# A change to a kernel

A Trainium2 kernel in raw Bass. Each change is traced through the code before it is run; then its result is given, and at the end why.

## The reference

~~~python
import numpy as np
import jax
import jax.numpy as jnp
def _softmax(x, axis=-1):
    return jax.nn.softmax(x, axis=axis)
def _gelu(x):
    return jax.nn.gelu(x, approximate=True)
def _silu(x):
    return jax.nn.silu(x)
def _sigmoid(x):
    return jax.nn.sigmoid(x)
def _layernorm(x, axis=-1, eps=1e-05):
    m = jnp.mean(x, axis=axis, keepdims=True)
    v = jnp.var(x, axis=axis, keepdims=True)
    return (x - m) / jnp.sqrt(v + eps)
def _scatter_add(tgt, idx, src, axis=0):
    return tgt.at[idx].add(src)
def _segment_sum(src, seg, n):
    return jax.ops.segment_sum(src, seg, n)
kernel_name = 'mk_adj_preln_d1_adj_r2_3937d6'
def setup_inputs(seed: int=0):
    np.random.seed(seed)
    _w = jnp.asarray
    def _rec_inputs():
        import jax
        import jax.numpy as jnp
        _gk = jax.random.key(seed)
        x = 7.22e-05 + 1 * jax.random.normal(jax.random.fold_in(_gk, 1), (8, 2048, 128), jnp.float32)
        _a = jax.random.bernoulli(jax.random.fold_in(_gk, 2), 0.000976562, (2048, 2048))
        _a = jnp.logical_or(_a, jnp.swapaxes(_a, -1, -2))
        _a = jnp.logical_or(_a, jnp.eye(2048, dtype=bool))
        _af = _a.astype(jnp.float32)
        _af = _af * jax.random.uniform(jax.random.fold_in(_gk, 3), (2048, 2048), jnp.float32, 0.05, 0.119748)
        adj = _af
        return (x, adj)
    x, adj = _rec_inputs()
    def _L0_gnn_setup():
        import jax, jax.numpy as jnp
        import numpy as np
        B, N, F_IN, F_OUT = (8, 2048, 128, 128)
        key = jax.random.key(seed)
        k1, k2, k3 = jax.random.split(key, 3)
        H = jax.random.normal(k1, (B, N, F_IN), dtype=jnp.float32)
        W = jax.random.normal(k2, (F_IN, F_OUT), dtype=jnp.float32) * (1.0 / np.sqrt(F_IN))
        A = jax.random.normal(k3, (N, N), dtype=jnp.float32) * (1.414 * np.sqrt(2.0 / (N + N)))
        return {'H': H, 'W': W, 'A': A}
    _L0_gnn_all = _L0_gnn_setup()
    _L0_gnn_in = {k: v for k, v in _L0_gnn_all.items() if k in ('W',)}
    del _L0_gnn_all
    return {'x': x, 'adj': adj, 'L0_gnn_W': _L0_gnn_in['W']}
def reference(x, adj, L0_gnn_W):
    import jax
    import jax.numpy as jnp
    def _L0_gnn_ref(H, W, A):
        import jax, jax.numpy as jnp
        import numpy as np
        B, N, F_IN, F_OUT = (8, 2048, 128, 128)
        HW = jnp.einsum('bnf,fo->bno', H, W)
        A_norm = jax.nn.relu((A + A.T) * 0.5)
        D = jnp.sum(A_norm, axis=1)
        D_safe = jnp.where(D > 0, D, 1.0)
        d_inv_sqrt = jnp.where(D > 0, D_safe ** (-0.5), 0.0)
        DAD = d_inv_sqrt[:, None] * A_norm * d_inv_sqrt[None, :]
        L_norm = jnp.eye(N, dtype=H.dtype) - DAD
        out = jnp.einsum('nm,bmo->bno', L_norm, HW)
        return jax.nn.relu(out)
    h = jnp.maximum(_layernorm(x, axis=-1), 0.0)
    x = x + _L0_gnn_ref(h, L0_gnn_W, adj)
    return x
_drawn_inputs = setup_inputs
def setup_inputs(seed=0):
    import zlib
    import numpy as np
    out = dict(_drawn_inputs(seed))
    spreads = {}
    factors = {}
    for name, (base, spread) in spreads.items():
        noise = np.random.default_rng([zlib.crc32(name.encode()), seed]).standard_normal(out[name].shape)
        drawn = base * np.exp(spread * noise) if base else spread * noise
        out[name] = jnp.asarray(drawn.astype(out[name].dtype))
    for name, factor in factors.items():
        out[name] = (out[name] * factor).astype(out[name].dtype)
    return out
~~~

## The kernel

This version passes the check below. Parts that the changes do not touch are left out, as marked.

~~~python
from contextlib import ExitStack
import concourse.bass as bass
from concourse import mybir
from concourse.alu_op_type import AluOpType as ALU
F32 = mybir.dt.float32
F16 = mybir.dt.float16
U32 = mybir.dt.uint32
ACT = mybir.ActivationFunctionType
AX_X = mybir.AxisListType.X
P = 128
GRP = 4
WIDE = GRP * P
EPS = 1e-5
H_SCALE = 2.0 ** 10
W_SCALE = 2.0 ** 10
G_SCALE = 2.0 ** -16
L_EXP = 11
DVE_MIRRORS = [(1, 3), (1, 3), (1, 3), (1, 3), (1, 3), (1, 3)]
LN_BATCH = 2
LN_SLOTS = 4
LN_OPS = 5
LN_RING = 3
STAT_AHEAD = 11
LN_STEP = 1
SPARES = 2
LEAD = 6
PAIR = 2
IDLE_TURNS = (6, 8)
W_AT = (7, 10)
ADD_AT = (9, 12)
STORE_AT = (11, 14)
FIRST_W_AT = (3, 6)
FORM_AT = (1, 3, 5)
FORM_HI = (2, 4, 6)
FORM_LO = (3, 5, 7)
FORM_OUT = (5, 7, 9)
CHAIN_HI = (3, 4, 5)
CHAIN_LO = (4, 5, 6)
PAIR_AT = (4, 5)
SUM_AT = (2, 5, 6)
W_PART_AT = ((4, 3), (6, 3), (7, 4), (8, 4))
ACCS = 6
SUMS = 3
POOL_UNITS = (4, 6)
EARLY_LO = {6: [4, 5]}
DSV_AT = (9, 12)
LATE_H = -0.5
H_EARLY = [-8, -7, -6, -6, -5, -5, LATE_H, LATE_H]
FORM_SLOTS = 4
PLAIN_ACCS = 4
def gnn_layer(nc, x, adj, w, out):
    B, N, F = x.shape
    T = N // P
    G = T // GRP
    QUARTERS = B // PAIR
    UNITS = T // PAIR
    HALF = T // 2
    PLAIN = QUARTERS * G // 2
    SLOTS = T * PLAIN
    PLAIN_TILES = PLAIN * PAIR
    TILES = 2 * PLAIN_TILES
    STEPS = T * G // 2
    PIECES = G * T
    T3_FROM = PIECES - HALF
    ORDER = [1, 2, 6, 3, 5, 7, 4]
    PARTS = QUARTERS * len(ORDER)
    assert (QUARTERS, F, w.shape[1]) == (4, P, P)
    RSTD_SCALE = H_SCALE * F ** 0.5
# ... lines 69 to 72 left out
    def by_dve(s, k):
        p = pairs.index(s)
        return sum(len(ks) for ks in DVE_MIRRORS[:p]) + DVE_MIRRORS[p].index(k) + 1
    def by_act(s, k):
        p = pairs.index(s)
        return sum(GRP - len(ks) for ks in DVE_MIRRORS[:p]) + [c for c in range(GRP) if c not in DVE_MIRRORS[p]].index(k) + 1
    mirrors_at = {s: [p for p in pairs if done[p] == s] for s in range(len(steps))}
    FRONT = len(steps)
    x_step = [0, 0, 0, 0, 1, 1, 2, 2]
    stat_slot = [-10, -10, -10, -10, -9, -9, -8, -8]
    h_slot = H_EARLY
    h_slot += [13, 15, 18, 20, 23, 25, 28, 31]
    h_slot += [T * 2 + 1 + 4 * k for k in range(UNITS)] + [T * 4 + 1 + 4 * k for k in range(UNITS)]
    stat_slot += [max(h_slot[UNITS + k - k % LN_BATCH] - STAT_AHEAD, 0) + k % LN_BATCH for k in range(3 * UNITS)]
    pair_slot = {stat_slot[u]: u // LN_BATCH for u in range(UNITS + LN_BATCH - 1, QUARTERS * UNITS, LN_BATCH)}
    form_slot = [33 + 10 * i for i in range(HALF)]
    first_pair_slot = [T * (PLAIN - 1) + 2, T * (PLAIN - 1) + 7]
    h_at, stat_at = {}, {}
    for u in range(QUARTERS * UNITS):
        h_at.setdefault(h_slot[u], []).append(u)
        stat_at.setdefault(stat_slot[u], []).append(u)
    assert [u for slot in sorted(h_at) for u in h_at[slot]] == list(range(QUARTERS * UNITS))
    assert [u for slot in sorted(stat_at) for u in stat_at[slot]] == list(range(QUARTERS * UNITS))
    def tile_of(e):
        if e < PLAIN_TILES:
            s, b = e // PAIR, e % PAIR
            return PAIR * (s // 2) + b, s % 2
        q, c = (e - PLAIN_TILES) // 4, (e - PLAIN_TILES) % 4
        b, j = [(0, 0), (0, 1), (1, 1), (1, 0)][c]
        return PAIR * q + b, 2 + j
# ... lines 103 to 106 left out
    t_forms = nc.dram_tensor("t_forms", (3, HALF, P, 2 * WIDE), F16, kind="Internal").ap()
    with ExitStack() as ctx:
        def sb(name, shape, dt=F32):
            return ctx.enter_context(nc.sbuf_tensor(name, shape, dt))
        def sem(name):
            return ctx.enter_context(nc.semaphore(name))
        S = sb("S", [P, T, N])
        L16 = S[:].bitcast(F16)
        hbuf = sb("hbuf", [P, QUARTERS * UNITS, 2, WIDE], F16)
# ... lines 116 to 138 left out
        ps = ctx.enter_context(nc.psum_tensor("ps", [P, 8, WIDE], F32))
        p1_v, w_u = (work[:, i, :] for i in (2, 3))
        pair_buf = work[:, 0:2, :]
        def summed(q, k):
            return ps[:, part_bank(q, k), :]
        T_BANK, XN_BANK = 4, 5
        def x_buf(u, b0=0, b1=GRP):
            home = hbuf[:, u + 2 * UNITS if u < 2 * UNITS else u].rearrange("p c w -> p (c w)").bitcast(F32)
            return home[:, b0 * P:b1 * P]
        def xn_buf(u, b0=0, b1=GRP):
            return x_buf(u, b0, b1) if u < UNITS else ps[:, XN_BANK, b0 * P:b1 * P]
        def piece_of(t):
            if t < STEPS:
                return t % T, t // T
            if t >= T3_FROM:
                return t - T3_FROM, 3
            i, r = (t - STEPS) // 3, (t - STEPS) % 3
            return [(i, 2), (i + HALF, 2), (i + HALF, 3)][r]
        def upper(t):
            mt, g = piece_of(t)
            return L16[:, mt, (2 * g + 1) * WIDE:(2 * g + 2) * WIDE]
        def l_hi(t):
            return spare[:, t, :] if t < SPARES else upper(t - SPARES)
        def l_lo(t):
            mt, g = piece_of(t)
            return L16[:, mt, 2 * g * WIDE:(2 * g + 1) * WIDE]
        def s_piece(t):
            mt, g = piece_of(t)
            return S[:, mt, g * WIDE:(g + 1) * WIDE]
        def chain_of(name, i):
            return T3_FROM + i if name == "T3" else STEPS + 3 * i + ["B11", "B21", "B22"].index(name)
        def back_lo(f, i):
            return l_lo([T, 0, T + HALF][f] + i)
        def back_hi(f, i):
            if f == 2 and i >= HALF - SPARES:
                return upper(HALF + i)
            return upper([T, 0, T + HALF][f] + i)
        def b_operand(k, i):
            if k in (4, 5, 6):
                f = {5: 0, 6: 1, 4: 2}[k]
                return back_hi(f, i), back_lo(f, i)
            t = chain_of({1: "B11", 2: "B21", 3: "B22", 7: "T3"}[k], i)
            return l_hi(t), l_lo(t)
# ... lines 182 to 193 left out
        def a_operand(q, k, i):
            if k in (1, 2, 4):
                at = {1: 0, 2: 2, 4: 3}[k] * P
                return [hbuf[:, q * UNITS + i, part, at:at + P] for part in range(2)]
            a, c = {7: (0, 0), 5: (0, 1), 3: (1, 0), 6: (1, 1)}[k]
            return [a_home(q, a, part, i // 2)[:, i % 2, c * P:(c + 1) * P] for part in range(2)]
# ... lines 200 to 259 left out
        rstd_ready = sem("rstd_ready")
        xn2_ready = sem("xn2_ready")
        sum_ready = sem("sum_ready")
        prod_scaled = sem("prod_scaled")
        def wait_x(eng, u):
            if u < 2 * UNITS:
                eng.wait_ge(x_in[u], 16 * PAIR)
            else:
                eng.wait_ge(x2_in[u % 4], 16 * PAIR * ((u - 2 * UNITS) // 4 + 1))
        def wait_xn(eng, u):
            if u < UNITS:
                eng.wait_ge(xn_ready, u + 1)
            else:
                eng.wait_ge(xn2_ready, u - UNITS + 1)
        def wait_h_lo(eng, count):
            first, last = POOL_UNITS
            if first < count <= last:
                eng.wait_ge(h_lo_pool, count - first)
            else:
                eng.wait_ge(h_lo_ready, count if count <= first else count - (last - first))
        def acc_bank(e):
            if e < PLAIN_TILES:
                return e % PLAIN_ACCS
            q, c = (e - PLAIN_TILES) // 4, (e - PLAIN_TILES) % 4
            return part_bank(q, [2, 3, 7, 4][c])
        def part_at(q, k):
            return len(ORDER) * q + ORDER.index(k)
        def part_bank(q, k):
            return part_at(q, k) % ACCS
        def wait_sum(eng, e):
            if e < PLAIN_TILES:
                eng.wait_ge(acc_done, e + 1)
            else:
                q, c = (e - PLAIN_TILES) // 4, (e - PLAIN_TILES) % 4
                eng.wait_ge([c11_ready, c12_ready, c22_ready, c21_ready][c], q + 1)
        def wait_spilled(eng):
            for s in t_out:
                eng.wait_ge(s, 16 * 3 * HALF // FORM_SLOTS)
        def pair_in(r):
            q, k = r // len(ORDER), r % len(ORDER)
            if k < 2:
                return q * (UNITS // 2) + 2 + k
            return (q + 1) * (UNITS // 2) + PAIR_AT.index(k) if k in PAIR_AT and q + 1 < QUARTERS else None
        def w_at(r, i):
            q, k = r // len(ORDER), r % len(ORDER)
            if r == 0 and i in FIRST_W_AT:
                return [PLAIN_TILES - 2 + FIRST_W_AT.index(i)]
            if r == PARTS - 1 and i == HALF - 1:
                return [TILES - 2]
            tiles = [PLAIN_TILES + 4 * q + W_PART_AT.index((k, i))] if (k, i) in W_PART_AT else []
            if q and (k + len(ORDER), i) in W_PART_AT:
                tiles.append(PLAIN_TILES + 4 * (q - 1) + W_PART_AT.index((k + len(ORDER), i)))
            return tiles
        def taken_in(r):
            q, k = r // len(ORDER), r % len(ORDER)
            e = PLAIN_TILES + 4 * q
            if r == 1:
                return [e - 2, e - 1]
            if r == PARTS - 1:
                return [e + 1]
            return [e] if k == 5 else [e - 3 + k] if q and k < 3 else []
        def dsv_slot(e):
            g = tile_of(e)[1]
            return g % 2, g + 1
        block = ctx.enter_context(nc.Block())
        @block.sync
        def _(sp):
            def load_x(u):
                done = x_in[u] if u < 2 * UNITS else x2_in[u % 4]
                for i in range(PAIR):
                    sp.dma_start(x_buf(u, PAIR * i, PAIR * (i + 1)).rearrange("p (b f) -> p b f", b=PAIR),
                                 x_v[u // UNITS, u % UNITS, i]).then_inc(done, 16)
            def load_sums(e):
                b, g = tile_of(e)
                sp.dma_start(sums[:, e % SUMS, :].rearrange("p (i f) -> p i f", i=GRP),
                             x_rows[b, g]).then_inc(sums_in[e % SUMS], 16)
            def store_sums(e):
                b, g = tile_of(e)
                sp.wait_ge(sum_ready, e + 1)
                sp.dma_start(out_rows[b, g],
                             sums[:, e % SUMS, :].rearrange("p (i f) -> p i f", i=GRP)).then_inc(out_done[e % SUMS], 16)
            def load_adj(i, j):
                whole = (i, j) != steps[-1]
                for k0, done in [(0, adj_in[i][j])] if whole else [(0, adj_in[i][j]), (GRP // 2, adj_half)]:
                    k1 = GRP if whole else k0 + GRP // 2
                    sp.dma_start(S[:, GRP * i + k0:GRP * i + k1, j * WIDE:(j + 1) * WIDE],
                                 adj_v[i][:, k0:k1, j * WIDE:(j + 1) * WIDE]).then_inc(done, 16)
            sp.dma_start(w_raw, w).then_inc(w_in, 16)
            for s, (i, j) in enumerate(steps):
                load_adj(i, j)
                if i < j:
                    load_adj(j, i)
                for u in range(UNITS):
                    if x_step[u] == s:
                        load_x(u)
            for u in range(UNITS, 2 * UNITS):
                load_x(u)
            for e in range(SUMS):
                load_sums(e)
            def reload_x(k):
                sp.wait_ge(h_hi_ready, k + 1)
                wait_h_lo(sp, k + 1)
                if k >= 4:
                    sp.wait_ge(x2_in[k % 4], 16 * PAIR * (k // 4))
                load_x(2 * UNITS + k)
            def spill_form(n):
                sp.wait_ge(t_hi_ready, n + 1)
                sp.wait_ge(t_lo_ready, n + 1)
                sp.dma_start(t_forms[n % 3, n // 3], form16[:, n % FORM_SLOTS, :]).then_inc(t_out[n % FORM_SLOTS], 16)
            def reload_form(f):
                wait_spilled(sp)
                mt, g = piece_of([T, 0, T + HALF][f])
                lo, hi = slice(2 * g * WIDE, (2 * g + 1) * WIDE), slice((2 * g + 1) * WIDE, (2 * g + 2) * WIDE)
                back = t_forms[f].rearrange("i p (h c) -> h p i c", h=2)
                own = HALF - SPARES if f == 2 else HALF
                sp.dma_start(L16[:, mt:mt + own, hi], back[0, :, 0:own]).then_inc(t_in[f], 16)
                if own < HALF:
                    sp.dma_start(L16[:, T - SPARES:T, WIDE:2 * WIDE], back[0, :, own:HALF]).then_inc(t_in[f], 16)
                sp.dma_start(L16[:, mt:mt + HALF, lo], back[1]).then_inc(t_in[f], 16)
            def result(e):
                store_sums(e)
                if e + SUMS < TILES:
                    sp.wait_ge(out_done[e % SUMS], 16 * (e // SUMS + 1))
                    load_sums(e + SUMS)
            for k in range(UNITS):
                reload_x(k)
            for tau in range(SLOTS):
# ... lines 387 to 391 left out
                for i in range(HALF):
                    for f in range(3):
                        if form_slot[i] + FORM_OUT[f] == tau:
                            spill_form(3 * i + f)
            sp.wait_ge(acc_done, PLAIN_TILES - PAIR)
            reload_form(1)
            sp.wait_ge(acc_done, PLAIN_TILES)
# ... lines 399 to 405 left out
        def _(pool):
            nc.gpsimd.memset(ident[:], 0.0).then_inc(ident_zero, 1)
            nc.gpsimd.memset(mhalf[:], -0.5).then_inc(ident_zero, 1)
            pool.wait_ge(ident_zero, 2)
            nc.gpsimd.affine_select(out=ident[:], in_=ident[:], compare_op=ALU.not_equal, fill=1.0, base=0,
                                    pattern=[[-1, P]], channel_multiplier=1).then_inc(ident_ready, 1)
            def normalise(first):
                k = first // LN_BATCH
                slot = first % LN_SLOTS
                neg_mean, v, y, t = (lnt[:, k % LN_RING, i, :] for i in range(4))
                mean_e, m2_e, mean_o, m2_o = (stats[:, slot:slot + LN_BATCH, :, i].rearrange("p u b -> p (u b)")
                                              for i in (1, 2, 4, 5))
                at = LN_OPS * k
                pool.wait_ge(stats_ready, first + LN_BATCH)
                if first >= UNITS + LN_RING * LN_BATCH:
                    pool.wait_ge(xn2_ready, first - (LN_RING - 1) * LN_BATCH - UNITS)
                nc.gpsimd.tensor_tensor(t, mean_e, mean_o, ALU.subtract).then_inc(ln_halves, 1)
                nc.gpsimd.tensor_tensor(neg_mean, mean_e, mean_o, ALU.add).then_inc(ln_halves, 1)
                nc.gpsimd.tensor_tensor(v, m2_e, m2_o, ALU.add).then_inc(ln_halves, 1)
                pool.wait_ge(ln_halves, 6 * k + 1)
                nc.gpsimd.tensor_tensor(t, t, t, ALU.mult).then_inc(ln_halves, 1)
                pool.wait_ge(ln_halves, 6 * k + 2)
                nc.gpsimd.tensor_scalar(neg_mean, neg_mean, -0.5, 0.0, ALU.mult, ALU.add).then_inc(ln_halves, 1)
                pool.wait_ge(ln_halves, 6 * k + 4)
                nc.gpsimd.tensor_scalar(t, t, 0.25 * F, EPS * F, ALU.mult, ALU.add).then_inc(ln_halves, 1)
                pool.wait_ge(ln_halves, 6 * k + 6)
                nc.gpsimd.tensor_tensor(v, v, t, ALU.add).then_inc(ln_v_ready, 1)
                pool.wait_ge(ln_v_ready, k + 1)
                nc.gpsimd.tensor_tensor(y, v, mhalf[:], ALU.pow).then_inc(ln_chain, 1)
                pool.wait_ge(ln_chain, at + 1)
                nc.gpsimd.tensor_tensor(t, v, y, ALU.mult).then_inc(ln_chain, 1)
                pool.wait_ge(ln_chain, at + 2)
                nc.gpsimd.tensor_tensor(t, t, y, ALU.mult).then_inc(ln_chain, 1)
                pool.wait_ge(ln_chain, at + 3)
                nc.gpsimd.tensor_scalar(t, t, -0.5 * RSTD_SCALE, 1.5 * RSTD_SCALE, ALU.mult, ALU.add).then_inc(ln_chain, 1)
                pool.wait_ge(ln_chain, at + 4)
                nc.gpsimd.tensor_tensor(y, y, t, ALU.mult).then_inc(ln_chain, 1)
                pool.wait_ge(ln_chain, at + 5)
                if first >= UNITS:
                    nc.gpsimd.tensor_tensor(neg_mean, neg_mean, y, ALU.mult).then_inc(rstd_ready, 1)
                    return
                for u in range(first, first + LN_BATCH):
                    for b in range(GRP):
                        c = (u - first) * GRP + b
                        last = nc.gpsimd.tensor_scalar(xn_buf(u, b, b + 1), x_buf(u, b, b + 1), neg_mean[:, c:c + 1],
                                                       y[:, c:c + 1], ALU.add, ALU.mult)
                    last.then_inc(xn_raw if POOL_UNITS[0] <= u < POOL_UNITS[1] else xn_ready, 1)
                    if not POOL_UNITS[0] <= u < POOL_UNITS[1]:
                        continue
                    pool.wait_ge(xn_raw, u - POOL_UNITS[0] + 1)
                    nc.gpsimd.tensor_scalar(xn_buf(u), xn_buf(u), 0.0, None, ALU.max).then_inc(xn_ready, 1)
            def scale_rows(g):
                if g >= 2:
                    pool.wait_ge(prod_taken, PLAIN_TILES - PAIR * (4 - g) + PAIR)
                nc.gpsimd.tensor_tensor(
                    dsv[:, g % 2, :].rearrange("p (i f) -> p i f", i=GRP),
                    svec[:].unsqueeze(1).to_broadcast([P, GRP, P]),
                    dpos[:, GRP * g:GRP * (g + 1)].unsqueeze(2).to_broadcast([P, GRP, P]),
                    ALU.mult).then_inc(dsv_ready, 1)
            def add_x(e):
                pool.wait_ge(prod_taken, e + 1)
                pool.wait_ge(sums_in[e % SUMS], 16 * (e // SUMS + 1))
                nc.gpsimd.tensor_tensor(sums[:, e % SUMS, :], res[:, e % 2, :], sums[:, e % SUMS, :],
                                        ALU.add).then_inc(sum_ready, 1)
            def split_h_lo(u):
                pool.wait_ge(h_hi_ready, u + 1)
                nc.gpsimd.tensor_tensor(hbuf[:, u, 1, :], xn_buf(u), hbuf[:, u, 0, :], ALU.subtract).then_inc(h_lo_pool, 1)
            for u in range(0, UNITS, LN_BATCH):
                normalise(u)
                for v in EARLY_LO.get(u, []):
                    split_h_lo(v)
            for tau in range(SLOTS):
                if tau in DSV_AT:
                    if tau == DSV_AT[0]:
                        pool.wait_ge(d_ready, 2)
                    scale_rows(DSV_AT.index(tau))
                if tau - LN_STEP in pair_slot:
# ... lines 483 to 491 left out
        def _(act):
            act.wait_ge(ident_ready, 1)
            nc.scalar.activation(gmax[:, 3:4], ident[:, 0:1], ACT.Sqrt)
            def relu_s(s, k):
                i, j = steps[s]
                n = GRP * j + k
                act.wait_ge(a_added, GRP * s + k + 1)
                piece = S[:, n, i * WIDE:(i + 1) * WIDE]
                nc.scalar.activation(piece, piece, ACT.Relu, accum_out=deg_part[:, n, i:i + 1]).then_inc(s_ready, 1)
            def take_mirror(s, k):
                i, j = steps[s]
                r = GRP * i + k
                act.wait_ge(m_turned, GRP * pairs.index(s) + k + 1)
                nc.scalar.activation(S[:, r, j * WIDE:(j + 1) * WIDE], ps[:, 4 + k, :], ACT.Copy,
                                     accum_out=deg_part[:, r, j:j + 1]).then_inc(m_taken_act, 1)
            def normalise(u):
                k = u // LN_BATCH
                neg_mean, y = (lnt[:, k % LN_RING, i, :] for i in (0, 2))
                act.wait_ge(rstd_ready, k - UNITS // LN_BATCH + 1)
                if u > UNITS:
                    wait_h_lo(act, u)
                for b in range(GRP):
                    c = u % LN_BATCH * GRP + b
                    last = nc.scalar.activation(xn_buf(u, b, b + 1), x_buf(u, b, b + 1), ACT.Relu,
                                                bias=neg_mean[:, c:c + 1], scale=y[:, c:c + 1])
                last.then_inc(xn2_ready, 1)
            def split_h_hi(u):
                wait_xn(act, u)
                nc.scalar.activation(hbuf[:, u, 0, :], xn_buf(u), ACT.Relu).then_inc(h_hi_ready, 1)
            def split_l_hi(t):
                if t >= SPARES:
                    act.wait_ge(l_lo_ready, t - SPARES + 1)
                mt, g = piece_of(t)
                if mt // GRP == g:
                    act.wait_ge(s_diag, mt + 1)
                if t >= T3_FROM:
                    act.wait_ge(t3_ready, t - T3_FROM + 1)
                    nc.scalar.activation(l_hi(t), s_piece(t), ACT.Copy).then_inc(l_hi_ready, 1)
                else:
                    nc.scalar.activation(l_hi(t), s_piece(t), ACT.Copy, scale=dneg[:, mt:mt + 1]).then_inc(l_hi_ready, 1)
            def scale_b12(i):
                b12 = s_piece(chain_of("T3", i))
                nc.scalar.activation(b12, b12, ACT.Copy, scale=dneg[:, i:i + 1]).then_inc(b12_ready, 1)
            def split_t_hi(n):
                act.wait_ge(t_ready, n + 1)
                if n >= FORM_SLOTS:
                    act.wait_ge(t_out[n % FORM_SLOTS], 16 * (n // FORM_SLOTS))
                nc.scalar.activation(form16[:, n % FORM_SLOTS, 0:WIDE], ps[:, T_BANK, :], ACT.Copy).then_inc(t_hi_ready, 1)
            def split_pair_hi(n):
                q, p = n // (UNITS // 2), n % (UNITS // 2)
                act.wait_ge(s_chain, 5 * (n + 1))
                if q:
                    act.wait_ge(part_done, part_at(q - 1, 3) + 1)
                else:
                    act.wait_ge(acc_done, PLAIN_TILES - PAIR)
                for a in range(2):
                    last = nc.scalar.activation(a_home(q, a, 0, p), pair_buf[:, :, 2 * a * P:2 * (a + 1) * P], ACT.Copy)
                last.then_inc(s_hi_ready, 1)
            def copy_p1(q):
                act.wait_ge(part_done, len(ORDER) * q + 1)
                if q:
                    act.wait_ge(c22_ready, q)
                else:
                    wait_spilled(act)
                nc.scalar.activation(p1_v, summed(q, 1), ACT.Copy).then_inc(p1_copied, 1)
            def split_g_hi(e):
                wait_sum(act, e)
                if e >= 2:
                    act.wait_ge(prod_done, e - 1)
                nc.scalar.activation(g16[:, e % 2, 0, :], ps[:, acc_bank(e), :], ACT.Copy,
                                     scale=G_SCALE).then_inc(g_hi_ready, 1)
            for s in range(len(steps)):
                for k in range(GRP):
                    relu_s(s, k)
                    for p in mirrors_at[s]:
                        if k not in DVE_MIRRORS[pairs.index(p)]:
                            take_mirror(p, k)
                for u in h_at.get(s - FRONT, []):
                    split_h_hi(u)
            act.wait_ge(deg_safe, 1)
            nc.scalar.activation(deg[:, 1, :], dsafe[:], ACT.Sqrt).then_inc(deg_root, 1)
            for u in h_at.get(LATE_H, []):
                split_h_hi(u)
            act.wait_ge(d_ready, 1)
            for t in range(LEAD):
                split_l_hi(t)
            for tau in range(SLOTS):
                s = tau // T
                if s and tau % T < PAIR:
                    split_g_hi(PAIR * (s - 1) + tau % T)
                if tau + LEAD < STEPS:
                    split_l_hi(tau + LEAD)
                for u in h_at.get(tau, []):
                    if u >= UNITS:
                        normalise(u)
                    split_h_hi(u)
                for i in range(HALF):
                    if form_slot[i] == tau:
                        scale_b12(i)
                    for f in range(3):
                        if form_slot[i] + FORM_HI[f] == tau:
# ... lines 593 to 617 left out
        def _(dve):
            def statistics(u):
                wait_x(dve, u)
                if u >= LN_SLOTS:
                    dve.wait_ge(ln_v_ready, (u - LN_SLOTS) // LN_BATCH + 1)
                for b in range(GRP):
                    last = nc.vector.bn_stats(stats[:, u % LN_SLOTS, b, :], x_buf(u, b, b + 1))
                last.then_inc(stats_ready, 1)
            def split_h_lo(u):
                dve.wait_ge(h_hi_ready, u + 1)
                nc.vector.scalar_tensor_tensor(hbuf[:, u, 1, :], xn_buf(u), 0.0, hbuf[:, u, 0, :], ALU.max,
                                               ALU.subtract).then_inc(h_lo_ready, 1)
            def add_transposed(s, k):
                i, j = steps[s]
                dve.wait_ge(a_turned, GRP * s + (k + 1 if i < j else GRP))
                piece = S[:, GRP * j + k, i * WIDE:(i + 1) * WIDE]
                nc.vector.tensor_tensor(piece, ps[:, k, :], piece, ALU.add).then_inc(a_added, 1)
            def take_mirror(s, k):
                i, j = steps[s]
                r = GRP * i + k
                dve.wait_ge(m_turned, GRP * pairs.index(s) + k + 1)
                nc.vector.tensor_scalar(S[:, r, j * WIDE:(j + 1) * WIDE], ps[:, 4 + k, :], 0.0, None, ALU.max, ALU.add,
                                        accum_out=deg_part[:, r, j:j + 1]).then_inc(m_taken_dve, 1)
            def take_diag(mt):
                d = S[:, mt, mt * P:(mt + 1) * P]
                nc.vector.scalar_tensor_tensor(d, ident[:], dminus[:, mt:mt + 1], d, ALU.mult, ALU.add).then_inc(s_diag, 1)
            def split_l_lo(t):
                dve.wait_ge(l_hi_ready, t + 1)
                if t >= T3_FROM:
                    nc.vector.tensor_tensor(l_lo(t), s_piece(t), l_hi(t), ALU.subtract).then_inc(l_lo_ready, 1)
                else:
                    mt = piece_of(t)[0]
                    nc.vector.scalar_tensor_tensor(l_lo(t), s_piece(t), dneg[:, mt:mt + 1], l_hi(t), ALU.mult,
                                                   ALU.subtract).then_inc(l_lo_ready, 1)
# ... lines 652 to 664 left out
            def third_form(i):
                mt = i + HALF
                dve.wait_ge(t_ready, 3 * i + 1)
                b12 = s_piece(chain_of("T3", i))
                nc.vector.scalar_tensor_tensor(b12, s_piece(chain_of("B22", i)), dneg[:, mt:mt + 1], b12, ALU.mult,
                                               ALU.subtract).then_inc(t3_ready, 1)
            def split_t_lo(n):
                dve.wait_ge(t_hi_ready, n + 1)
                nc.vector.tensor_tensor(form16[:, n % FORM_SLOTS, WIDE:2 * WIDE], ps[:, T_BANK, :],
                                        form16[:, n % FORM_SLOTS, 0:WIDE], ALU.subtract).then_inc(t_lo_ready, 1)
            def combine_pair(n):
                q, p = n // (UNITS // 2), n % (UNITS // 2)
                u = q * UNITS + 2 * p
                wait_h_lo(dve, UNITS * QUARTERS)
                if n:
                    dve.wait_ge(s_lo_ready, n)
                else:
                    wait_spilled(dve)
                nc.vector.tensor_tensor(pair_buf, hbuf[:, u:u + 2, 0, :], hbuf[:, u:u + 2, 1, :], ALU.add).then_inc(s_chain, 1)
                a11, a21, a12, a22 = (pair_buf[:, :, i * P:(i + 1) * P] for i in range(4))
                s3, s1, s4, s2 = a11, a21, a12, a22
# ... lines 686 to 693 left out
            def split_pair_lo(n):
                q, p = n // (UNITS // 2), n % (UNITS // 2)
                dve.wait_ge(s_hi_ready, n + 1)
                for a in range(2):
                    last = nc.vector.tensor_tensor(a_home(q, a, 1, p), pair_buf[:, :, 2 * a * P:2 * (a + 1) * P],
                                                   a_home(q, a, 0, p), ALU.subtract)
                last.then_inc(s_lo_ready, 1)
            def sum_c11(q):
                dve.wait_ge(p1_copied, q + 1)
                dve.wait_ge(part_done, part_at(q, 2) + 1)
                nc.vector.tensor_tensor(summed(q, 2), summed(q, 2), p1_v, ALU.add).then_inc(c11_ready, 1)
            def sum_w(q):
                dve.wait_ge(part_done, part_at(q, 6) + 1)
                if q:
                    dve.wait_ge(c21_ready, q)
                nc.vector.tensor_tensor(w_u, summed(q, 6), p1_v, ALU.add).then_inc(w_ready, 1)
            def sum_c12(q):
                dve.wait_ge(part_done, part_at(q, 5) + 1)
                dve.wait_ge(w_ready, q + 1)
                nc.vector.tensor_tensor(p1_v, summed(q, 5), w_u, ALU.add).then_inc(v_ready, 1)
                dve.wait_ge(v_ready, q + 1)
                nc.vector.tensor_tensor(summed(q, 3), summed(q, 3), p1_v, ALU.add).then_inc(c12_ready, 1)
            def sum_c22(q):
                dve.wait_ge(part_done, part_at(q, 7) + 1)
                nc.vector.tensor_tensor(w_u, summed(q, 7), w_u, ALU.add).then_inc(u_ready, 1)
                dve.wait_ge(u_ready, q + 1)
                nc.vector.tensor_tensor(summed(q, 7), summed(q, 7), p1_v, ALU.add).then_inc(c22_ready, 1)
            def sum_c21(q):
                dve.wait_ge(part_done, len(ORDER) * (q + 1))
                dve.wait_ge(u_ready, q + 1)
                nc.vector.tensor_tensor(summed(q, 4), summed(q, 4), w_u, ALU.add).then_inc(c21_ready, 1)
            def split_g_lo(e):
                dve.wait_ge(g_hi_ready, e + 1)
                nc.vector.scalar_tensor_tensor(g16[:, e % 2, 1, :], ps[:, acc_bank(e), :], G_SCALE, g16[:, e % 2, 0, :],
                                               ALU.mult, ALU.subtract).then_inc(g_lo_ready, 1)
            def take_product(e):
                dve.wait_ge(prod_done, e + 1)
                slot, count = dsv_slot(e)
                dve.wait_ge(dsv_ready, count)
                if e >= 2:
                    dve.wait_ge(sum_ready, e - 1)
                nc.vector.scalar_tensor_tensor(res[:, e % 2, :], ps[:, 6 + e % 2, :], 0.0, dsv[:, slot, :],
                                               ALU.max, ALU.mult).then_inc(prod_taken, 1)
            def finish_product(e):
                dve.wait_ge(prod_done, e + 1)
                slot, count = dsv_slot(e)
                dve.wait_ge(dsv_ready, count)
                dve.wait_ge(sum_ready, e)
                dve.wait_ge(sums_in[e % SUMS], 16 * (e // SUMS + 1))
                prod = ps[:, 6 + e % 2, :]
                nc.vector.tensor_tensor(prod, prod, dsv[:, slot, :], ALU.mult).then_inc(prod_scaled, 1)
                dve.wait_ge(prod_scaled, e - PLAIN_TILES + 1)
                nc.vector.scalar_tensor_tensor(sums[:, e % SUMS, :], prod, 0.0, sums[:, e % SUMS, :], ALU.max,
                                               ALU.add).then_inc(sum_ready, 1)
# ... lines 748 to 750 left out
            dve.wait_ge(w_summed, 1)
            nc.vector.tensor_scalar(w_sum, ps[:, 6, 0:P], 1e-30, None, ALU.max).then_inc(w_chain, 1)
            dve.wait_ge(w_chain, 3)
            nc.vector.tensor_scalar(w_sum.bitcast(U32), w_sum.bitcast(U32), 0x7F800000, None,
# ... lines 755 to 791 left out
            dve.wait_ge(max_turned, 1)
            nc.vector.reduce_max(top, ps[:, 4, 0:P], AX_X).then_inc(deg_chain, 1)
            dve.wait_ge(deg_chain, 4)
            nc.vector.tensor_tensor(t, t, y, ALU.mult).then_inc(deg_chain, 1)
# ... lines 796 to 806 left out
            nc.vector.tensor_scalar(dpos[:], y, unscale, 2.0 ** (64 - L_EXP), ALU.mult, ALU.mult).then_inc(d_ready, 1)
            dve.wait_ge(d_ready, 1)
            for tau in range(SLOTS):
                s = tau // T
                if tau == 0:
                    for t in range(LEAD):
                        if t == 4:
                            split_h_lo(6)
                            split_h_lo(7)
                        take_diag(t + 1)
                        split_l_lo(t)
                    nc.vector.tensor_scalar(npos[:], dneg[:], -1.0, None, ALU.mult).then_inc(d_ready, 1)
                if s and tau % T < PAIR:
                    split_g_lo(PAIR * (s - 1) + tau % T)
                if tau + LEAD < STEPS:
# ... lines 822 to 831 left out
                for i in range(HALF):
# ... lines 833 to 835 left out
                    for f in range(3):
                        if form_slot[i] + FORM_AT[f] == tau:
                            if i == 0 and f == 0:
                                dve.wait_ge(d_ready, 3)
                            if f == 0:
                                take_diag(HALF + i)
                                dve.wait_ge(s_diag, HALF + i + 1)
                            form_t(3 * i + f)
                            if f == 0:
# ... lines 845 to 888 left out
        def _(pe):
            pe.wait_ge(w_chain, 2)
            nc.tensor.matmul(ps[:, 6, 0:P], ones, w_abs, start=True, stop=True).then_inc(w_summed, 1)
            pe.wait_ge(ident_ready, 1)
            def turn_adj(s, k):
                i, j = steps[s]
                n = GRP * j + k
                if s:
                    pe.wait_ge(a_added, GRP * (s - 1) + k + 1)
                for q in range(GRP):
                    last = nc.tensor.transpose(ps[:, k, q * P:(q + 1) * P], S[:, GRP * i + q, n * P:(n + 1) * P], ident[:])
                last.then_inc(a_turned, 1)
            def turn_last(s):
                i, j = steps[s]
                for q in range(GRP):
                    if q == GRP // 2:
                        pe.wait_ge(adj_half, 16)
                    for k in range(GRP):
# ... lines 907 to 910 left out
                        if q == GRP - 1:
                            last.then_inc(a_turned, 1)
            def turn_mirror(s, k):
                i, j = steps[s]
                r, p = GRP * i + k, pairs.index(s)
                if p:
                    if k in DVE_MIRRORS[p - 1]:
                        pe.wait_ge(m_taken_dve, by_dve(pairs[p - 1], k))
                    else:
                        pe.wait_ge(m_taken_act, by_act(pairs[p - 1], k))
                for q in range(GRP):
                    last = nc.tensor.transpose(ps[:, 4 + k, q * P:(q + 1) * P], S[:, GRP * j + q, r * P:(r + 1) * P], ident[:])
                last.then_inc(m_turned, 1)
            for s, (i, j) in enumerate(steps):
                pe.wait_ge(adj_in[i][j], 16)
# ... lines 926 to 936 left out
            def keep_busy(bank, turns):
                for i in range(turns):
                    nc.tensor.matmul(ps[:, bank, :], hbuf[:, 0, 0, 0:P], hbuf[:, 0, 0, :], start=True, stop=True)
            pe.wait_ge(m_taken_dve, sum(len(ks) for ks in DVE_MIRRORS))
            pe.wait_ge(h_hi_ready, 1)
            keep_busy(7, IDLE_TURNS[0])
            pe.wait_ge(max_ready, 1)
            nc.tensor.transpose(ps[:, 4, 0:P], gmax[:, 0:1].to_broadcast([P, P]), ident[:]).then_inc(max_turned, 1)
            keep_busy(7, IDLE_TURNS[1])
            def products(s, mt):
                q, g = s // 2, s % 2
                u, t = q * UNITS + mt % UNITS, g * T + mt
                if s < 2:
                    pe.wait_ge(l_hi_ready, t + 1)
                if s % 2 == 0 and mt < UNITS:
                    wait_h_lo(pe, u + 1)
                for b in range(PAIR):
                    e = PAIR * s + b
                    if mt == 0 and e >= PLAIN_ACCS:
                        pe.wait_ge(g_lo_ready, e - PLAIN_ACCS + 1)
                    acc, at = ps[:, acc_bank(e), :], (mt // UNITS * PAIR + b) * P
                    nc.tensor.matmul(acc, hbuf[:, u, 0, at:at + P], l_hi(t), start=(mt == 0), stop=False)
                    nc.tensor.matmul(acc, hbuf[:, u, 1, at:at + P], l_hi(t), start=False, stop=False)
                if s < 2:
                    pe.wait_ge(l_lo_ready, t + 1)
                for b in range(PAIR):
                    acc, at = ps[:, acc_bank(PAIR * s + b), :], (mt // UNITS * PAIR + b) * P
                    last = nc.tensor.matmul(acc, hbuf[:, u, 0, at:at + P], l_lo(t), start=False, stop=(mt == T - 1))
                    if mt == T - 1:
                        last.then_inc(acc_done, 1)
            def part(q, k, i):
                starts, ends = i == 0, i == HALF - 1
                a_hi, a_lo = a_operand(q, k, i)
                b_hi, b_lo = b_operand(k, i)
                acc = ps[:, part_bank(q, k), :]
                nc.tensor.matmul(acc, a_hi, b_hi, start=starts, stop=False)
                nc.tensor.matmul(acc, a_hi, b_lo, start=False, stop=False)
                last = nc.tensor.matmul(acc, a_lo, b_hi, start=False, stop=ends)
                if ends:
                    last.then_inc(part_done, 1)
            def wait_part(q, k):
                r = part_at(q, k)
                if r < PLAIN_ACCS:
                    pe.wait_ge(g_lo_ready, PLAIN_TILES - PLAIN_ACCS + r + 1)
                elif r == T_BANK:
                    pe.wait_ge(t_lo_ready, 3 * HALF)
                elif r == XN_BANK:
                    wait_h_lo(pe, UNITS * QUARTERS)
                else:
                    q0, k0 = (r - ACCS) // len(ORDER), ORDER[(r - ACCS) % len(ORDER)]
                    if k0 in (1, 6, 5):
                        pe.wait_ge({1: p1_copied, 6: w_ready, 5: v_ready}[k0], q0 + 1)
                    else:
                        pe.wait_ge(g_lo_ready, PLAIN_TILES + 4 * q0 + [2, 3, 7, 4].index(k0) + 1)
                if q == 0 and k in (4, 5, 6):
                    f = {5: 0, 6: 1, 4: 2}[k]
                    pe.wait_ge(t_in[f], 48 if f == 2 else 32)
                if q == 0 and k == 1:
                    pe.wait_ge(l_lo_ready, T3_FROM)
            def multiply_w(e):
                pe.wait_ge(g_lo_ready, e + 1)
                if e == 0:
                    pe.wait_ge(w_chain, 8)
                if e >= 2:
                    pe.wait_ge(prod_taken if e - 2 < PLAIN_TILES else sum_ready, e - 1)
                for i in range(GRP):
                    acc, cols = ps[:, 6 + e % 2, i * P:(i + 1) * P], slice(i * P, (i + 1) * P)
                    nc.tensor.matmul(acc, g16[:, e % 2, 0, cols], w16[:, 0, :], start=True, stop=False)
                    nc.tensor.matmul(acc, g16[:, e % 2, 0, cols], w16[:, 1, :], start=False, stop=False)
                    last = nc.tensor.matmul(acc, g16[:, e % 2, 1, cols], w16[:, 0, :], start=False, stop=True)
                last.then_inc(prod_done, 1)
            for s in range(PLAIN):
                for mt in range(T):
                    products(s, mt)
                    if s and mt in W_AT:
                        multiply_w(PAIR * (s - 1) + W_AT.index(mt))
            for r in range(PARTS):
                q, k = r // len(ORDER), r % len(ORDER)
                wait_part(q, ORDER[k])
                for i in range(HALF):
                    if ORDER[k] in (3, 5, 6, 7) and i % 2 == 0:
                        pe.wait_ge(s_lo_ready, UNITS // 2 * q + i // 2 + 1)
# ... lines 1019 to 1024 left out
_INS = ["x", "adj", "L0_gnn_W"]
def kernel(**inputs):
# ... lines 1027 to 1032 left out
    for name in _INS:
        a = _np.ascontiguousarray(inputs[name])
        arrays[f"in_{name}_dram"] = a
        args.append(nc.dram_tensor(f"in_{name}_dram", a.shape, _mybir.dt.from_np(a.dtype), kind="ExternalInput").ap())
    x = arrays["in_x_dram"]
    out = nc.dram_tensor("out_0_dram", x.shape, _mybir.dt.from_np(x.dtype), kind="ExternalOutput").ap()
# ... lines 1039 to 1042 left out
~~~

## The check

Each version is built for the chip and then run in the instruction-level simulator with its race detector on. The run must end, and the outputs must be finite and agree with the reference within bounds. A version can fail by a data race, a semaphore race, a deadlock, NaN or inf, wrong values, a read of memory that it has not written, or a refusal by the build. The simulator fills memory that was never written with NaN and refuses most reads of bytes that still belong to an earlier tile. The race detector takes semaphore waits and drains, with what follows from them, as order. Queue order serves between TensorE's matmuls and transposes, except in the row-tile case below; on another engine it does not order a compute instruction's write after an earlier compute instruction's read, whatever the distance. It also counts as data races, when nothing orders them, two engines on one PSUM bank and 32-partition quadrant, reads included; two matmuls from different row tiles of one tiling mode into one bank and quadrant; and two Pool instructions in which different Q7 cores both read or both write the same 16 partitions, the cores being counted from each operand's start partition. A wait on an engine's compute instruction covers its earlier compute instructions. Most reads of SBUF or PSUM bytes last written under another tensor's name are refused, padding included.

## Change 1, to the kernel above

~~~diff
--- before.py
+++ after.py
@@ -42,10 +42,11 @@
 ACCS = 6
 SUMS = 3
 POOL_UNITS = (4, 6)
-EARLY_LO = {6: [4, 5]}
+EARLY = 6
+LATE_H = (8, 10)
+EARLY_LO = {4: [4, 5]}
 DSV_AT = (9, 12)
-LATE_H = -0.5
-H_EARLY = [-8, -7, -6, -6, -5, -5, LATE_H, LATE_H]
+H_EARLY = [-8, -7, -6, -6, -5, -5]
 FORM_SLOTS = 4
 PLAIN_ACCS = 4
 def gnn_layer(nc, x, adj, w, out):
@@ -78,13 +79,13 @@
         return sum(GRP - len(ks) for ks in DVE_MIRRORS[:p]) + [c for c in range(GRP) if c not in DVE_MIRRORS[p]].index(k) + 1
     mirrors_at = {s: [p for p in pairs if done[p] == s] for s in range(len(steps))}
     FRONT = len(steps)
-    x_step = [0, 0, 0, 0, 1, 1, 2, 2]
-    stat_slot = [-10, -10, -10, -10, -9, -9, -8, -8]
-    h_slot = H_EARLY
+    x_step = [0, 0, 0, 0, 1, 1]
+    stat_slot = [-10, -10, -10, -10, -9, -9, 0, 1]
+    h_slot = H_EARLY + list(LATE_H)
     h_slot += [13, 15, 18, 20, 23, 25, 28, 31]
     h_slot += [T * 2 + 1 + 4 * k for k in range(UNITS)] + [T * 4 + 1 + 4 * k for k in range(UNITS)]
     stat_slot += [max(h_slot[UNITS + k - k % LN_BATCH] - STAT_AHEAD, 0) + k % LN_BATCH for k in range(3 * UNITS)]
-    pair_slot = {stat_slot[u]: u // LN_BATCH for u in range(UNITS + LN_BATCH - 1, QUARTERS * UNITS, LN_BATCH)}
+    pair_slot = {stat_slot[u]: u // LN_BATCH for u in range(EARLY + LN_BATCH - 1, QUARTERS * UNITS, LN_BATCH)}
     form_slot = [33 + 10 * i for i in range(HALF)]
     first_pair_slot = [T * (PLAIN - 1) + 2, T * (PLAIN - 1) + 7]
     h_at, stat_at = {}, {}
@@ -146,10 +147,11 @@
             home = hbuf[:, u + 2 * UNITS if u < 2 * UNITS else u].rearrange("p c w -> p (c w)").bitcast(F32)
             return home[:, b0 * P:b1 * P]
         def xn_buf(u, b0=0, b1=GRP):
-            return x_buf(u, b0, b1) if u < UNITS else ps[:, XN_BANK, b0 * P:b1 * P]
+            return x_buf(u, b0, b1) if u < EARLY else ps[:, XN_BANK, b0 * P:b1 * P]
+        row_tiles = list(range(EARLY)) + list(range(UNITS, UNITS + EARLY)) + [m for m in range(T) if m % UNITS >= EARLY]
         def piece_of(t):
             if t < STEPS:
-                return t % T, t // T
+                return row_tiles[t % T], t // T
             if t >= T3_FROM:
                 return t - T3_FROM, 3
             i, r = (t - STEPS) // 3, (t - STEPS) % 3
@@ -167,12 +169,15 @@
             return S[:, mt, g * WIDE:(g + 1) * WIDE]
         def chain_of(name, i):
             return T3_FROM + i if name == "T3" else STEPS + 3 * i + ["B11", "B21", "B22"].index(name)
+        back_at = [(0, 1), (0, 0), (HALF, 1)]
         def back_lo(f, i):
-            return l_lo([T, 0, T + HALF][f] + i)
+            mt, g = back_at[f]
+            return L16[:, mt + i, 2 * g * WIDE:(2 * g + 1) * WIDE]
         def back_hi(f, i):
+            mt, g = back_at[f]
             if f == 2 and i >= HALF - SPARES:
-                return upper(HALF + i)
-            return upper([T, 0, T + HALF][f] + i)
+                g = 0
+            return L16[:, mt + i, (2 * g + 1) * WIDE:(2 * g + 2) * WIDE]
         def b_operand(k, i):
             if k in (4, 5, 6):
                 f = {5: 0, 6: 1, 4: 2}[k]
@@ -267,10 +272,10 @@
             else:
                 eng.wait_ge(x2_in[u % 4], 16 * PAIR * ((u - 2 * UNITS) // 4 + 1))
         def wait_xn(eng, u):
-            if u < UNITS:
+            if u < EARLY:
                 eng.wait_ge(xn_ready, u + 1)
             else:
-                eng.wait_ge(xn2_ready, u - UNITS + 1)
+                eng.wait_ge(xn2_ready, u - EARLY + 1)
         def wait_h_lo(eng, count):
             first, last = POOL_UNITS
             if first < count <= last:
@@ -349,10 +354,10 @@
                 load_adj(i, j)
                 if i < j:
                     load_adj(j, i)
-                for u in range(UNITS):
+                for u in range(EARLY):
                     if x_step[u] == s:
                         load_x(u)
-            for u in range(UNITS, 2 * UNITS):
+            for u in range(EARLY, 2 * UNITS):
                 load_x(u)
             for e in range(SUMS):
                 load_sums(e)
@@ -368,7 +373,7 @@
                 sp.dma_start(t_forms[n % 3, n // 3], form16[:, n % FORM_SLOTS, :]).then_inc(t_out[n % FORM_SLOTS], 16)
             def reload_form(f):
                 wait_spilled(sp)
-                mt, g = piece_of([T, 0, T + HALF][f])
+                mt, g = back_at[f]
                 lo, hi = slice(2 * g * WIDE, (2 * g + 1) * WIDE), slice((2 * g + 1) * WIDE, (2 * g + 2) * WIDE)
                 back = t_forms[f].rearrange("i p (h c) -> h p i c", h=2)
                 own = HALF - SPARES if f == 2 else HALF
@@ -417,8 +422,8 @@
                                               for i in (1, 2, 4, 5))
                 at = LN_OPS * k
                 pool.wait_ge(stats_ready, first + LN_BATCH)
-                if first >= UNITS + LN_RING * LN_BATCH:
-                    pool.wait_ge(xn2_ready, first - (LN_RING - 1) * LN_BATCH - UNITS)
+                if first >= EARLY + LN_RING * LN_BATCH:
+                    pool.wait_ge(xn2_ready, first - (LN_RING - 1) * LN_BATCH - EARLY)
                 nc.gpsimd.tensor_tensor(t, mean_e, mean_o, ALU.subtract).then_inc(ln_halves, 1)
                 nc.gpsimd.tensor_tensor(neg_mean, mean_e, mean_o, ALU.add).then_inc(ln_halves, 1)
                 nc.gpsimd.tensor_tensor(v, m2_e, m2_o, ALU.add).then_inc(ln_halves, 1)
@@ -441,7 +446,7 @@
                 pool.wait_ge(ln_chain, at + 4)
                 nc.gpsimd.tensor_tensor(y, y, t, ALU.mult).then_inc(ln_chain, 1)
                 pool.wait_ge(ln_chain, at + 5)
-                if first >= UNITS:
+                if first >= EARLY:
                     nc.gpsimd.tensor_tensor(neg_mean, neg_mean, y, ALU.mult).then_inc(rstd_ready, 1)
                     return
                 for u in range(first, first + LN_BATCH):
@@ -470,7 +475,7 @@
             def split_h_lo(u):
                 pool.wait_ge(h_hi_ready, u + 1)
                 nc.gpsimd.tensor_tensor(hbuf[:, u, 1, :], xn_buf(u), hbuf[:, u, 0, :], ALU.subtract).then_inc(h_lo_pool, 1)
-            for u in range(0, UNITS, LN_BATCH):
+            for u in range(0, EARLY, LN_BATCH):
                 normalise(u)
                 for v in EARLY_LO.get(u, []):
                     split_h_lo(v)
@@ -507,8 +512,8 @@
             def normalise(u):
                 k = u // LN_BATCH
                 neg_mean, y = (lnt[:, k % LN_RING, i, :] for i in (0, 2))
-                act.wait_ge(rstd_ready, k - UNITS // LN_BATCH + 1)
-                if u > UNITS:
+                act.wait_ge(rstd_ready, k - EARLY // LN_BATCH + 1)
+                if u > EARLY:
                     wait_h_lo(act, u)
                 for b in range(GRP):
                     c = u % LN_BATCH * GRP + b
@@ -570,8 +575,6 @@
                     split_h_hi(u)
             act.wait_ge(deg_safe, 1)
             nc.scalar.activation(deg[:, 1, :], dsafe[:], ACT.Sqrt).then_inc(deg_root, 1)
-            for u in h_at.get(LATE_H, []):
-                split_h_hi(u)
             act.wait_ge(d_ready, 1)
             for t in range(LEAD):
                 split_l_hi(t)
@@ -582,8 +585,7 @@
                 if tau + LEAD < STEPS:
                     split_l_hi(tau + LEAD)
                 for u in h_at.get(tau, []):
-                    if u >= UNITS:
-                        normalise(u)
+                    normalise(u)
                     split_h_hi(u)
                 for i in range(HALF):
                     if form_slot[i] == tau:
@@ -810,9 +812,6 @@
                 s = tau // T
                 if tau == 0:
                     for t in range(LEAD):
-                        if t == 4:
-                            split_h_lo(6)
-                            split_h_lo(7)
                         take_diag(t + 1)
                         split_l_lo(t)
                     nc.vector.tensor_scalar(npos[:], dneg[:], -1.0, None, ALU.mult).then_inc(d_ready, 1)
@@ -943,26 +942,27 @@
             pe.wait_ge(max_ready, 1)
             nc.tensor.transpose(ps[:, 4, 0:P], gmax[:, 0:1].to_broadcast([P, P]), ident[:]).then_inc(max_turned, 1)
             keep_busy(7, IDLE_TURNS[1])
-            def products(s, mt):
+            def products(s, i):
                 q, g = s // 2, s % 2
-                u, t = q * UNITS + mt % UNITS, g * T + mt
+                mt, t = row_tiles[i], g * T + i
+                u = q * UNITS + mt % UNITS
                 if s < 2:
                     pe.wait_ge(l_hi_ready, t + 1)
                 if s % 2 == 0 and mt < UNITS:
                     wait_h_lo(pe, u + 1)
                 for b in range(PAIR):
                     e = PAIR * s + b
-                    if mt == 0 and e >= PLAIN_ACCS:
+                    if i == 0 and e >= PLAIN_ACCS:
                         pe.wait_ge(g_lo_ready, e - PLAIN_ACCS + 1)
                     acc, at = ps[:, acc_bank(e), :], (mt // UNITS * PAIR + b) * P
-                    nc.tensor.matmul(acc, hbuf[:, u, 0, at:at + P], l_hi(t), start=(mt == 0), stop=False)
+                    nc.tensor.matmul(acc, hbuf[:, u, 0, at:at + P], l_hi(t), start=(i == 0), stop=False)
                     nc.tensor.matmul(acc, hbuf[:, u, 1, at:at + P], l_hi(t), start=False, stop=False)
                 if s < 2:
                     pe.wait_ge(l_lo_ready, t + 1)
                 for b in range(PAIR):
                     acc, at = ps[:, acc_bank(PAIR * s + b), :], (mt // UNITS * PAIR + b) * P
-                    last = nc.tensor.matmul(acc, hbuf[:, u, 0, at:at + P], l_lo(t), start=False, stop=(mt == T - 1))
-                    if mt == T - 1:
+                    last = nc.tensor.matmul(acc, hbuf[:, u, 0, at:at + P], l_lo(t), start=False, stop=(i == T - 1))
+                    if i == T - 1:
                         last.then_inc(acc_done, 1)
             def part(q, k, i):
                 starts, ends = i == 0, i == HALF - 1
@@ -1006,10 +1006,10 @@
                     last = nc.tensor.matmul(acc, g16[:, e % 2, 1, cols], w16[:, 0, :], start=False, stop=True)
                 last.then_inc(prod_done, 1)
             for s in range(PLAIN):
-                for mt in range(T):
-                    products(s, mt)
-                    if s and mt in W_AT:
-                        multiply_w(PAIR * (s - 1) + W_AT.index(mt))
+                for i in range(T):
+                    products(s, i)
+                    if s and i in W_AT:
+                        multiply_w(PAIR * (s - 1) + W_AT.index(i))
             for r in range(PARTS):
                 q, k = r // len(ORDER), r % len(ORDER)
                 wait_part(q, ORDER[k])
~~~

### Trace

1. Hunks, in order.
 - Constants: EARLY = 6, LATE_H = (8, 10), EARLY_LO keyed 4, H_EARLY has six entries.
 - Tables: x_step, stat_slot, h_slot, pair_slot.
 - xn_buf: units 6 and 7 move to PSUM bank 5. row_tiles permutes piece_of for t < 32.
 - back_at, back_lo, back_hi, reload_form: explicit (mt, g).
 - wait_xn, x loads, Pool and ACT normalise: UNITS becomes EARLY (xn_ready, xn2_ready, rstd_ready, lnt).
 - ACT and DVE: the special code for units 6 and 7 is removed.
 - PE products: loops over i, with mt = row_tiles[i].

2. Tables. h_slot is -8,-7,-6,-6,-5,-5,8,10,13,15,18,20,... and stays increasing. stat_slot is -10,-10,-10,-10,-9,-9,0,1,2,3,7,8,12,13,17,18,... Both order asserts hold. pair_slot is {1:3, 3:4, 8:5, 13:6, 18:7, ...}, so Pool handles pair 3 at tau 2. The Pool and DVE slot dispatches are partly left out. They already served units from 8 up through these tables, and the new slots 0, 1, 8, 10 lie in the same tau range.

3. Do the units 6 and 7 form a wait cycle? `statistics(6)` waits x_in[6], whose load is issued by SP before any SP wait, and ln_v_ready 2 from pair 1. Pool `normalise(6)` waits stats_ready 8 and raises rstd_ready to 1. ACT at tau 8 waits `k - EARLY // LN_BATCH + 1` = 3 - 3 + 1 = 1. PE first needs unit 6 at i = 12. Through that point ACT's and DVE's L splits wait on each other and not on PE. No cycle shows here.

4. Is the lnt ring reused too early? LN_RING = 3. Pair 3 takes slot 0 after pair 0, whose readers were Pool instructions; later Pool waits on ln_halves of pairs 1 and 2 cover them. Pairs 4 and 5 follow Pool pairs 1 and 2 likewise. Pair 6 (first = 12) waits xn2_ready 12 - 4 - 6 = 2, which is units 6 and 7 of pair 3. Pair 7 waits 4, units 8 and 9. Pair 8 waits 6. Each count names the last ACT reader of the slot.

5. Are stats slots safe? `statistics(8)` waits ln_v_ready 3 and `statistics(10)` waits 4, which is pair 3 at Pool tau 2. `statistics(14)` waits 6, pair 5 at Pool tau 9. Pool's pair 6 at tau 14 needs xn2_ready 2, reached at ACT tau 10. The chain moves forward.

6. Bank 5 is met earlier now, at tau 8. Mirror transposes wrote it for k = 1; every entry of DVE_MIRRORS holds 1, so DVE read it. ACT has waited d_ready 1, raised later on DVE, which covers those reads, and they had waited for PE's m_turned. Printed later uses of PE are banks 0-3, 4, 6 and 7 in this stretch; T_BANK is 4. `if u > EARLY: wait_h_lo(act, u)` gives h_lo_ready 5 for u = 7 (units 0-3 and 6 on DVE) and 6 for u = 8. That DVE read itself follows h_hi_ready, so ACT's own earlier read is ordered before the rewrite as well. The ACT and DVE accesses of one bank alternate under waits. GpSimd cannot touch PSUM by the Trainium skill's PSUM page; Pool's split_h_lo serves only 4 and 5, whose xn_buf is still SBUF.

7. EARLY_LO {4: [4, 5]}: after `normalise(4)`, Pool waits h_hi_ready 5 and 6. ACT produces those at slot -5 from xn_ready 5 and 6, just raised by Pool. ACT's front does not need Pool beyond that. h_lo_pool still reaches 2.

8. x homes. Unit 6 sits in hbuf[:, 22]. reload_x(6) overwrites it after h_hi_ready 7 and wait_h_lo 7. h_hi_ready 7 follows ACT's normalise(6), and rstd_ready there follows stats_ready, so every reader is finished. SP now stalls there until about tau 8 to 10, while spills begin after 33 and unit 16's statistics at 54.

9. row_tiles = 0-5, 8-13, 6, 7, 14, 15: a permutation of 16. PE, ACT and DVE all derive the row from t, so dneg[:, mt], the L piece and hbuf unit mt % 8 agree. At i = 0 start is set, at i = 15 acc_done is raised; one start per accumulator as before. Waits at s = 0: i = 0 to 5 want counts 1 to 6, i = 12 and 13 want 7 and 8.

10. Diagonals under the permutation. `if mt // GRP == g: act.wait_ge(s_diag, mt + 1)`. For g = 0, t = 0-3 is unchanged. For g = 1, mt 4, 5 are t = 20, 21 and mt 6, 7 are t = 28, 29, needing at most s_diag 8. Printed code takes diagonals 1-6 in the LEAD loop; diagonals 0 and 7 lie in left-out lines. The new order asks for mt 6 and 7 later (t = 28, 29 instead of 22, 23), so it cannot outrun them.

11. Upper-half recycling. l_hi(t) lands in upper(t - 2) once l_lo_ready is t - 1, so the f32 piece has been consumed. At the boundary, t = 16, 17 use rows 14, 15 of g = 0, and t = 32, 33 use rows 14, 15 of g = 1, because the last two entries of row_tiles are 14 and 15. Chain pieces from 32 on are unchanged.

12. Could reload_form overwrite a live operand?
 - f = 1 writes rows 0-7, g = 0 at acc_done 6. Those pieces are t = 0-5, 12, 13; their uppers hold l_hi 2-7, 14, 15. All belong to g = 0, finished after s = 2.
 - f = 0 writes rows 0-7, g = 1, holding l_hi 18-23, 30, 31, after acc_done 8.
 - f = 2 writes rows 8-13 upper, holding l_hi 24-29, then rows 14, 15 of g = 0, holding l_hi 16, 17. The kept uppers of rows 14, 15 in g = 1 hold chain operands l_hi 32, 33.
 back_hi for f = 2, i = 6, 7 sets g = 0, giving rows 14, 15 at WIDE:2*WIDE, exactly where the DMA puts them. The t_in counts 32 and 48 match two and three DMAs.

13. Removed blocks. The ACT splits at LATE_H and the DVE splits of 6 and 7 now come through h_at slots 8 and 10. The order of h_hi_ready and h_lo_ready increments stays 6, 7, 8. The bodies of form_t, combine_pair and a_home are partly or wholly left out; their printed callers and the chain pieces keep their indices.

14. Weighing. The riskiest new access is ACT's unguarded write of unit 6 into bank 5, closed by `act.wait_ge(d_ready, 1)`; next is the form reload under the permuted rows, closed by step 12. No fault follows from the printed lines. What remains is the left-out slot dispatch. The forecast is a pass.

Verdict before the run: it passes the check (chance of passing: 88 in 100).

### Result

The version passed the check.

## Why change 1 passed

A near version deadlocked:

~~~text
DeadlockException: Deadlock detected!
simulate(): machine quiescent with 50 timeline(s) still parked — deadlock:
  core 0 I-1019: parked on SemWait { wait: SyncWait { sync_type: semaphore, id: 171, ant_name: Some("l_lo_ready"), wait_mode: sem_ge_imm, wait_value: Some(5), wait_reg: None }, receive_overhead_ns: 8 }
  core 0 I-123: parked on SemWait { wait: SyncWait { sync_type: semaphore, id: 167, ant_name: Some("h_lo_pool"), wait_mode: sem_ge_imm, wait_value: Some(1), wait_reg: None }, receive_overhead_ns: 0 }
[cut]
~~~

From that version to this one:

~~~diff
--- before.py
+++ after.py
@@ -45,5 +45,5 @@
 EARLY = 6
 LATE_H = (8, 10)
-EARLY_LO = {6: [4, 5]}
+EARLY_LO = {4: [4, 5]}
 DSV_AT = (9, 12)
 H_EARLY = [-8, -7, -6, -6, -5, -5]
@@ -813,7 +813,4 @@
                 if tau == 0:
                     for t in range(LEAD):
-                        if t == 4:
-                            split_h_lo(6)
-                            split_h_lo(7)
                         take_diag(t + 1)
                         split_l_lo(t)
~~~

The case turns on in-order waits: a wait that heads a queue must have its increment reachable without what stands behind it. This rule comes from the code and the message.

In the near version DVE met `split_h_lo(6)` before `split_l_lo(4)` and so waited `h_hi_ready` 7. ACT raises that only at tau 8, after `split_l_hi(6)` at tau 0. That instruction waits `l_lo_ready` 6 - 2 + 1 = 5, while DVE had produced 4. This is exactly the message's `l_lo_ready` wait for 5. Deleting the two early DVE calls breaks the cycle. The splits of units 6 and 7 are then left to the slot dispatch, partly left out.

The second parked wait, `h_lo_pool` 1, has its own cause. `range(0, EARLY, LN_BATCH)` visits 0, 2 and 4, so `EARLY_LO = {6: [4, 5]}` was never looked up and nothing raised the semaphore. `wait_h_lo(eng, 5)` asks for 1. The message does not name the engine; SP's `reload_x(4)` and PE's `products(0, 4)` both issue such a wait. With key 4, Pool calls `split_h_lo(4)` and `split_h_lo(5)` after `normalise(4)`, which has already raised `xn_ready` to 6, so ACT can supply `h_hi_ready` 5 and 6.

In the kernel before the change both placements held: key 6 was visited, and ACT split units 6 and 7 at `LATE_H`, before `split_l_hi`.

The trace in hindsight. The forecast was right. Step 7 decided the Pool half: key 4 is visited and `h_lo_pool` reaches 2. Steps 3 and 13 touch the DVE half, but neither shows that the removed calls would have held `l_lo_ready` at 4 against ACT's wait for 5.

Step 8 is false in "unit 16's statistics at 54": `h_slot[16]` is 33, so its statistics slot is 33 - 11 = 22; 54 belongs to unit 24. SP's stall to about tau 8 to 10 still ends first.

Step 12 is false in "at acc_done 6", "finished after s = 2" and "after acc_done 8". `PLAIN` is 4 * 4 // 2 = 8, so `PLAIN_TILES` is 16: `reload_form(1)` waits `acc_done` 14, after s = 6, which is the last step with g = 0, and the next wait is for 16. Its conclusion stands.

Steps 2, 10 and 13 lean on left-out dispatch or diagonal lines. The pass settles those doubts for the simulator; a run on a chip is not run.

To carry over. When units move from a prologue into a slotted loop, check that every table key is still visited by the shortened range, and that no consumer left in the prologue waits for a producer now queued behind that prologue's own output.
